# A change to a kernel

A Trainium2 kernel in raw Bass. Each change is traced through the code before it is run; then its result is given, and at the end why.

## The inputs

From the reference program:

~~~python
kernel_name = 'mk_audio_tower_d1_tok_audfeat512_r4_853c15'
~~~

The reference program's inputs, by name, type and shape:

~~~text
x: float32 [8, 64, 1000]
L0_tok_W1: float32 [202, 808]
L0_tok_b1: float32 [808]
L0_tok_W2: float32 [808, 128]
L0_tok_b2: float32 [128]
L0_attn_A: float32 [32, 32]
L0_attn_B: float32 [32, 128]
L0_attn_C: float32 [128, 32]
L0_attn_D: float32 [128]
L0_attn_log_dt: float32 [128]
L0_attn_W_out: float32 [128, 128]
L0_attn_b_out: float32 [128]
L0_ffn_Wuz: float32 [256, 128]
L0_ffn_buz: float32 [256]
L0_ffn_Wwz: float32 [256, 256]
L0_ffn_bwz: float32 [256]
L0_ffn_Wur: float32 [256, 128]
L0_ffn_bur: float32 [256]
L0_ffn_Wwr: float32 [256, 256]
L0_ffn_bwr: float32 [256]
L0_ffn_Wu: float32 [256, 128]
L0_ffn_bu: float32 [256]
L0_ffn_Ww: float32 [256, 256]
L0_ffn_bw: float32 [256]
L0_ffn_Wo: float32 [128, 256]
L0_ffn_bo: float32 [128]
~~~

## The kernel

This version passes the check below. Parts that the changes do not touch are left out, as marked.

~~~python
from contextlib import ExitStack
import concourse.bass as bass
from concourse import mybir
ALU = mybir.AluOpType
ACT = mybir.ActivationFunctionType
F32 = mybir.dt.float32
BF16 = mybir.dt.bfloat16
F16 = mybir.dt.float16
U32 = mybir.dt.uint32
AX = mybir.AxisListType.X
HALF_PI = 1.5707963267948966
# ... lines 12 to 29 stand in the diff
    KP = dft.shape[0]
    PATCH = 2 * KP
    NS = LEN // PATCH
    NF = PATCH // 2 + 1
    T = NC * NS
    NT = T * NB
    HID = W1.shape[1]
    DM = W2.shape[1]
    N = A.shape[0]
    H = Wwz.shape[0]
    KH = H // 128
    CH = 16
    CT = CH * NB
    NCH = T // CH
    MC = -(-HID // 128)
    ML = HID - 128 * (MC - 1)
    NP = 4
    CP = NC // NP
    PT = CP * NS * NB
    HT = PT // 2
    QS = (-(-PT // CT) + 1) // 2, (PT // CT) // 2
    NG = 2 * NP
# ... lines 52 to 54 left out
    with ExitStack() as ctx:
        def sb(name, shape, dt=F32):
            return ctx.enter_context(nc.sbuf_tensor(name, shape, dt))
        def sem(name):
            return ctx.enter_context(nc.semaphore(name))
        x_sb = sb("x_sb", [128, NP, LEN])
        dft_sb = sb("dft_sb", [KP, 2, 2, NF])
        ident = sb("ident", [128, 128])
        ident_bf = sb("ident_bf", [128, 128], BF16)
        patT = sb("patT", [KP, 2, PT])
        magT = sb("magT", [NF, NT])
        angT = sb("angT", [NF, NT])
        absre = sb("absre", [NF, PT])
        imag = sb("imag", [NF, NP, PT])
        absim = sb("absim", [NF, NP, PT])
        neghalf = sb("neghalf", [NF, NP, PT])
        re2 = sb("re2", [NF, PT])
        im2 = sb("im2", [NF, PT])
        power = sb("power", [NF, PT])
        denom = sb("denom", [NF, PT])
        rdenom = sb("rdenom", [NF, PT])
# ... lines 76 to 78 left out
        bias_rows = sb("bias_rows", [32, 128])
        spare = sb("spare", [1, 3])
        biasT = sb("biasT", [128, 32])
        bsum = sb("bsum", [128, 3 * KH])
        gbias = sb("gbias", [128, 3 * KH])
# ... lines 84 to 99 left out
        Wout_sb = sb("Wout_sb", [128, DM])
        WoutT = sb("WoutT", [128, DM])
# ... lines 102 to 105 left out
        A_sb = sb("A_sb", [N, N])
        AT = sb("AT", [N, N])
        B_sb = sb("B_sb", [N, DM])
        dtrow = sb("dtrow", [1, DM])
        dtsum = sb("dtsum", [1, 1])
        dtcol = sb("dtcol", [128, 1])
# ... lines 112 to 117 left out
        eye = sb("eye", [128, N])
        eye2 = sb("eye2", [128, N])
        XY = sb("XY", [128, 2, N])
        Dn = sb("Dn", [128, N])
        AbarT = sb("AbarT", [128, N])
        BbarT = sb("BbarT", [DM, N])
# ... lines 124 to 131 left out
        WuT = sb("WuT", [128, 3 * KH, 128])
# ... lines 133 to 138 left out
        x2 = sb("x2", [128, DM])
        x2T = sb("x2T", [128, CT])
        gin = sb("gin", [128, CH, 3, KH * NB])
# ... lines 142 to 160 left out
        ps = ctx.enter_context(nc.psum_tensor("ps", [128, 8, 512], F32))
        def bank(i, p=128, w=512):
            return ps[0:p, i, 0:w]
# ... lines 164 to 173 left out
        ps_p = bank(2, 128, CT)
        ps_x = [bank(1, 128, CT), ps_p]
        ps_o = bank(7, 128, DM)
        x_in = [sem(f"x_in{g}") for g in range(NP)]
# ... lines 178 to 183 stand in the diff
        pool_passed = sem("pool_passed")
# ... lines 185 to 191 left out
        rden_done = sem("rden_done")
        fold_done = sem("fold_done")
        re_read = sem("re_read")
        im_read = sem("im_read")
        re2_im2 = sem("re2_im2")
        absim_done = sem("absim_done")
        power_done = sem("power_done")
        mag_done = sem("mag_done")
        den_done = sem("den_done")
        tang_done = sem("tang_done")
# ... lines 202 to 204 left out
        su_act = sem("su_act")
        su_dve = sem("su_dve")
        su_pool = sem("su_pool")
        su_pe = sem("su_pe")
        sq_psum = sem("sq_psum")
        b_psum = sem("b_psum")
        c_w_psum = sem("c_w_psum")
        wct_done = sem("wct_done")
        wT_done = sem("wT_done")
# ... lines 214 to 217 left out
        out_read = sem("out_read")
# ... lines 219 to 224 left out
        xT_copied = sem("xT_copied")
        h1b_done = sem("h1b_done")
        y0_psum = sem("y0_psum")
        y0_read = sem("y0_read")
# ... lines 229 to 231 left out
        xy_done = sem("xy_done")
        bar_done = sem("bar_done")
# ... lines 234 to 242 left out
        x2_done = sem("x2_done")
        x2T_psum = sem("x2T_psum")
        x2T_done = sem("x2T_done")
        gx_psum = sem("gx_psum")
        gin_done = sem("gin_done")
        gp_chain = sem("gp_chain")
# ... lines 249 to 267 left out
        res_done = sem("res_done")
# ... lines 269 to 275 stand in the diff
            return s0, s1, slice(128 * s0, 128 * s1)
        def group(n):
            return PT * (n // 2) + (n % 2) * GM, QS[n % 2]
        def msize(m):
            return 128 if m < MC - 1 else ML
        def gate_cols(m):
            return slice(m * NB, (m + 1) * NB)
        HALVES = 2 * NEWTON
        SLOTS, taken = {}, EARLY
        for n in range(NG):
            for m in range(MC):
                for slot in range(2):
                    if taken < HALVES and not (n in (2, 4) and slot == 1 and m in (XT_PIECE, SKIP_PIECE)):
# ... lines 289 to 304 stand in the diff
            return v.tensor_tensor_scan(out=dst, data0=coef[:].rearrange("p s i -> p (s i)"),
                                        data1=addend[:].rearrange("p s i -> p (s i)"), initial=0.0,
                                        op0=ALU.mult, op1=ALU.add)
# ... lines 308 to 331 left out
        def _(pool):
# ... lines 333 to 351 left out
            pool.dma_start(bias_rows[0:MC - 1, :],
                           b1[0:128 * (MC - 1)].rearrange("(m p) -> m p", p=128)).then_inc(rows_in, 16)
            pool.dma_start(bias_rows[MC - 1:MC, 0:ML],
                           b1[128 * (MC - 1):HID].rearrange("(m p) -> m p", m=1)).then_inc(rows_in, 16)
            for i, v in enumerate((bur, buz, bu, bwr, bwz, bw)):
                r = MC + KH * i
                pool.dma_start(bias_rows[r:r + KH, :],
# ... lines 359 to 373 stand in the diff
                pool.wait_ge(wT_done, g + 1)
                pool.tensor_scalar(part[0], src, W_CLAMP, -W_CLAMP, ALU.min, ALU.max).then_inc(wp_done, 1)
                pool.wait_ge(wp_done, 4 * g + 1)
                pool.tensor_tensor(wres[:], src, part[0], ALU.subtract).then_inc(wp_done, 1)
                pool.wait_ge(wp_done, 4 * g + 2)
                pool.tensor_copy(part[1], wres[:]).then_inc(wp_done, 1)
                pool.wait_ge(wp_done, 4 * g + 3)
                pool.tensor_tensor(part[2], wres[:], part[1], ALU.subtract).then_inc(wp_done, 1)
                pool.wait_ge(wp_done, 4 * g + 4)
            def tok_head(n):
                nq = group(n)[1]
                if n:
                    pool.wait_ge(y0_read, n)
                pool.wait_ge(out_read, n + 1)
                for q in range(nq):
                    last = pool.tensor_tensor(h1b[:, q, :], h1[:, q, :], bout_bc[:], ALU.add)
                last.then_inc(h1b_done, 1)
                pool.wait_ge(mv_done, n + 1)
# ... lines 392 to 412 stand in the diff
                src = gin[:, s0:s0 + CH // 2, g, :]
                part = [gparts[:, i, s0:s0 + CH // 2, g, :] for i in range(3)]
                pool.wait_ge(gin_done, 6 * c + 2 * g + 2)
                pool.sem_inc(pool_passed, 1)
                pool.tensor_copy(part[0], src).then_inc(gp_chain, 1)
                pool.wait_ge(gp_chain, base + 1)
# ... lines 419 to 424 left out
            def post(c):
                pool.wait_ge(mv2_done, c + 1)
                pool.sem_inc(pool_passed, 1)
                pool.tensor_scalar(vare2[:], mv2[:, 1:2], EPS, None, ALU.add).then_inc(ve2_done, 1)
                pool.wait_ge(ve2_done, c + 1)
                pool.tensor_tensor(rstd2[:], vare2[:], expo_ln[:, 0:1], ALU.pow).then_inc(rstd2_done, 1)
                pool.tensor_copy(hres[:, bass.ds(c * DM, DM)], h2[:]).then_inc(h2_stored, 1)
# ... lines 432 to 448 left out
            def body(c, first, last, first_store=False):
# ... lines 450 to 461 left out
                if not last:
# ... lines 463 to 472 stand in the diff
                body(c, False, False)
            body(NCH - 1, False, True)
            copy_states(NCH - 1, 1)
            result(NCH - 1, False)
# ... lines 477 to 492 stand in the diff
                if g and h == 0:
                    act.wait_ge(spec_psum, 2 * g)
                a.activation(patT[:, 0, cols], ps_patT(0, g, h)[:, 0:cols.stop - cols.start],
                             ACT.Copy).then_inc(patT0_copied, 1)
            def abs_re(g, h):
                act.wait_ge(spec_psum, 2 * g + h + 1)
                if g and h == 0:
                    act.wait_ge(ang_done, g)
# ... lines 501 to 519 stand in the diff
                a.activation(spare[:, i:i + 1], ones_row[:, 0:1], f)
            def newton(i):
                ps_nt, ps_nx = newton_bank(i)
                if i % 2 == 0:
                    act.wait_ge(nt_psum, i // 2 + 1)
                    a.activation(Dn[0:N, :], ps_nt, ACT.Copy).then_inc(dn_done, 1)
                else:
                    act.wait_ge(nx_psum, i // 2 + 1)
# ... lines 528 to 533 stand in the diff
            load_table(0, ACT.Sqrt)
# ... lines 535 to 538 left out
                abs_im(0, h)
# ... lines 540 to 558 stand in the diff
                a.activation(states[0:N, k * NB:(k + 1) * NB], ps_s[k // (CH // 2)][:, k1 * NB:(k1 + 1) * NB],
                             ACT.Tanh).then_inc(s_done, 1)
            def copy_weights(i):
                act.wait_ge(su_pe, 4 + i)
# ... lines 563 to 568 left out
                else:
# ... lines 570 to 572 left out
                    a.activation(WoT[:].rearrange("p a d -> p (a d)"), ps[:, b, 256:512], ACT.Copy,
                                 scale=1.0 / H_SCALE).then_inc(wT_done, 1)
            def copy_xT(n):
# ... lines 576 to 581 stand in the diff
                if (n, m, slot) in SCANS:
                    k = SCANS[n, m, slot]
                    ssm_tanh(k // CH, k % CH)
            for n in range(NG):
                nt = group(n)[1] * CT
                g = n // 2 + 1
                for m in range(MC):
# ... lines 589 to 592 left out
                    a.activation(hid[0:k, p % 2, 0:nt], ps_hid[p % 2][0:k, 0:nt], ACT.Gelu,
                                 bias=biasT[0:k, m:m + 1]).then_inc(gelu_done, 1)
# ... lines 595 to 611 left out
                    if n % 2 == 1 and g < NP and m == 2:
                        arctangent(g)
                    if n % 2 == 1 and g + 1 < NP and m in (4, 6):
# ... lines 615 to 642 stand in the diff
                    t = CH * c + j
# ... lines 644 to 647 left out
                    if scan_2 and j < CH - 1:
                        ssm_tanh(c + 2, j + 1)
                    if scan_3 and j == CH - 1:
# ... lines 651 to 656 stand in the diff
                        copy_gin(c + 1, j - GATES_AT - 1, False)
                    if out_before and j == LOGIT_AT + 1:
# ... lines 659 to 667 left out
            a.activation(tanh_o[:], logit[:], ACT.Tanh, scale=0.5).then_inc(tanho_done, 1)
# ... lines 669 to 679 stand in the diff
                if g and h == 0:
                    dve.wait_ge(spec_psum, 2 * g)
                v.tensor_scalar(patT[:, 1, cols], ps_patT(1, g, h)[:, 0:cols.stop - cols.start], 0.0, None,
                                ALU.add).then_inc(patT1_copied, 1)
            def read_spectra(g, h):
                cols = slice(h * HT, (h + 1) * HT)
                dve.wait_ge(spec_psum, 2 * g + h + 1)
                v.tensor_scalar(imag[:, g, cols], ps_im(g, h), 0.0, None, ALU.add).then_inc(im_read, 1)
                dve.wait_ge(absre_done, 2 * g + h + 1)
# ... lines 689 to 705 stand in the diff
                                ALU.bitwise_and).then_inc(sign_done, 1)
            def angle(g):
                dve.wait_ge(sign_done, g + 1)
# ... lines 709 to 720 stand in the diff
            dve.wait_ge(bf_ident, 3)
            dve.wait_ge(consts, 14)
            for i, src in enumerate((AT, A_sb)):
                v.scalar_tensor_tensor(out=Mt[:, i, :], in0=src[:], scalar=negdt[0:N, :], in1=eye[0:N, :],
                                       op0=ALU.mult, op1=ALU.add).then_inc(su_dve, 1)
# ... lines 726 to 741 left out
            dve.wait_ge(su_act, 4)
            v.tensor_tensor(bsum[:], biasT[:, MC:MC + 3 * KH], biasT[:, MC + 3 * KH:MC + 6 * KH],
                            ALU.add).then_inc(su_dve, 1)
            dve.wait_ge(su_dve, 12)
            v.tensor_scalar(gbias[:], bsum[:], G_SCALE, None, ALU.mult).then_inc(su_dve, 1)
# ... lines 747 to 762 stand in the diff
                if n:
                    dve.wait_ge(h1b_done, n)
# ... lines 765 to 770 stand in the diff
                last.then_inc(st_done, 1)
                dve.wait_ge(st_done, n + 1)
                for q in range(nq):
                    last = v.bn_aggr(mv[:, q, :], stats[:, q, :])
                last.then_inc(mv_done, 1)
            def norm(n):
                dve.wait_ge(rstd_done, n + 1)
                for q in range(group(n)[1]):
# ... lines 779 to 815 stand in the diff
                    dve.wait_ge(h2_stored, c)
                v.tensor_tensor(h2[:], ps_p, hres[:, bass.ds(c * DM, DM)], ALU.add).then_inc(h2_done, 1)
            def post_stats(c):
                dve.wait_ge(h2_done, c + 1)
                v.bn_stats(stats2[:], h2[:]).then_inc(st2_done, 1)
            def post_aggr(c):
                dve.wait_ge(st2_done, c + 1)
                dve.sem_inc(dve_passed, 1)
                v.bn_aggr(mv2[:], stats2[:]).then_inc(mv2_done, 1)
            def post_norm(c):
# ... lines 826 to 838 stand in the diff
                    h_prev = hseq[:, (j - 1) % CH, :, 1]
                    dve.wait_ge(r_done, t + 1)
                    v.scalar_tensor_tensor(out=rh_hi[:], in0=tanh_r[:], scalar=1.0, in1=h_prev,
                                           op0=ALU.add, op1=ALU.mult).then_inc(rh_hi_done, 1)
# ... lines 843 to 856 left out
                    if not first and j == CH // 2:
                        dve.wait_ge(hchunk_done, 2 * c)
                    scan(v, hseq[:, j].rearrange("p s i -> p (s i)")).then_inc(h_full, 1)
# ... lines 860 to 865 stand in the diff
                        post_stats(c + 1)
# ... lines 867 to 880 left out
        def _(pe):
            mm, tr = nc.tensor.matmul, nc.tensor.transpose
            def transposes(g, h):
                s0, s1, cols = patches(h)
                if h == 0:
                    pe.wait_ge(x_in[g], 16)
                if 2 * g + h > 1:
                    pe.wait_ge(patT0_copied, 2 * g + h)
                    pe.wait_ge(patT1_copied, 2 * g + h)
                for k in range(2):
                    for sg in range(s0, s1):
                        n0 = sg * PATCH + k * KP
                        last = tr(ps_patT(k, g, h)[:, (sg - s0) * 128:(sg - s0 + 1) * 128],
                                  x_sb[:, g, n0:n0 + KP], ident[:])
                last.then_inc(patT_psum, 1)
# ... lines 896 to 926 left out
            pe.wait_ge(su_dve, 2)
            pe.wait_ge(consts, 14)
            mm(bank(3)[:, 0:1], ones_row[:], dtsum[:], start=True, stop=True).then_inc(su_pe, 1)
            spectra(0, 0)
# ... lines 931 to 949 stand in the diff
            def ssm_step(c, k, first=False):
                if not first:
                    pe.wait_ge(s_done, CH * c + k)
                k0, k1 = (k - 1) % CH, k % (CH // 2)
                mm(ps_s[k // (CH // 2)][:, k1 * NB:(k1 + 1) * NB], AbarT[:], states[:, k0 * NB:(k0 + 1) * NB],
                   start=False, stop=(k1 == CH // 2 - 1), skip_group_check=True).then_inc(s_psum, 1)
            def ssm_out(c, first):
                pe.wait_ge(s_done, CH * (c + 1))
# ... lines 958 to 963 stand in the diff
                    pe.wait_ge(gru_in, 16 * 7)
                    pe.wait_ge(re_read, 2 * NP)
                    pe.wait_ge(im_read, 2 * NP)
                if i >= 3:
                    pe.wait_ge(wT_done, i - 2)
                if i < 3:
                    for k in range(KH):
                        for m in range(KH):
                            last = tr(bank(b)[:, k * H + m * 128:k * H + (m + 1) * 128],
                                      wnat[:, i, m, k * 128:(k + 1) * 128], ident[:])
# ... lines 974 to 982 left out
                last.then_inc(su_pe, 1)
            def serial(n, m, slot):
                if (n, m, slot) in SLOTS:
                    i = SLOTS[n, m, slot]
                    if n % 2 and (m, slot) == (0, 0):
                        pe.wait_ge(re_read, min(n + 3, 2 * NP))
                    newton(i)
                if (n, m, slot) in SCANS:
# ... lines 991 to 1001 stand in the diff
                    ssm_step(k // CH, k % CH, k == 0)
            def up(n, m, half):
                t0, nq = group(n)
# ... lines 1005 to 1011 left out
            def down(n, m):
                nq = group(n)[1]
# ... lines 1014 to 1022 left out
                if m == MC - 1:
# ... lines 1024 to 1029 stand in the diff
            def skip(n):
                t0, nq = group(n)
                pe.wait_ge(xT_copied, n + 1)
                for q in range(nq):
                    last = mm(ps_row[:, q * DM:(q + 1) * DM], xlnT[:, t0 + q * CT:t0 + (q + 1) * CT], WDT[:],
                              start=(q == 0), stop=(q == nq - 1), skip_group_check=True)
                last.then_inc(y0_psum, 1)
            pe.wait_ge(su_dve, 15)
            for n in range(NG):
                g = n // 2 + 1
                shared = n % 2 == 0 and n < NG - 2 and n > 0
                if n % 2 == 0:
# ... lines 1042 to 1052 stand in the diff
                        if m == 0 and n:
                            wait_newton(SLOTS[n, 0, 0] - 1)
                        spectra(g, m // 2)
                    if n and m == XT_PIECE:
                        if shared:
                            wait_newton(SLOTS[n, m, 0])
                        transpose_x(n - 1)
                    if n and m == SKIP_PIECE:
# ... lines 1061 to 1066 stand in the diff
                        transpose_weights(WEIGHTS_AT[(n, m + 1) if m < MC - 1 else (n + 1, 0)])
                    if m:
                        down(n, m - 1)
# ... lines 1070 to 1091 stand in the diff
                for i in range(3):
                    mm(ps_gate[g], ident_bf[:], gparts[:, i, j, g, :], start=(i == 0), stop=False,
# ... lines 1094 to 1107 left out
            def output_product(c, k):
                if k == 0:
                    pe.wait_ge(hchunk_done, 2 * c + 2)
                last = mm(ps_o, hchunk[:, k].rearrange("p t b -> p (t b)"), WoT[:, k, :],
# ... lines 1112 to 1133 stand in the diff
                for j in range(CH):
# ... lines 1135 to 1138 left out
                    recur_hi(0, h_hi[:, :, 1])
# ... lines 1140 to 1146 stand in the diff
                    recur_lo(1, h_lo[:]).then_inc(z_psum, 1)
# ... lines 1148 to 1155 left out
                    if post_next or j < CH - 1:
# ... lines 1157 to 1159 left out
                        place_inputs(*nxt, 0)
# ... lines 1161 to 1166 stand in the diff
                        transpose_x2(c + 1)
# ... lines 1168 to 1194 left out
    both = np.stack([cos, sin], axis=1).reshape(2, _PATCH // 2, 2, _PATCH // 2 + 1)
# ... lines 1196 to 1214 left out
~~~

## The check

Each version is built for the chip and then run in the instruction-level simulator with its race detector on. The run must end, and the outputs must be finite and agree with the reference within bounds. A version can fail by a data race, a semaphore race, a deadlock, NaN or inf, wrong values, a read of memory that it has not written, or a refusal by the build. The simulator fills memory that was never written with NaN and refuses most reads of bytes that still belong to an earlier tile.

## Change 1, to the kernel above

~~~diff
--- before.py
+++ after.py
@@ -12,18 +12,19 @@
 TINY = 1e-30
 TINY_POWER = 1e-34
 EPS = 1e-5
-NEWTON = 50
-EARLY = 16
-XT_PIECE, SKIP_PIECE = 3, 5
-SCAN_PIECE = 3
-SCAN_AHEAD = 6
-WEIGHTS_AT = {(5, 2): 0, (5, 3): 1, (5, 5): 2, (6, 1): 3, (6, 2): 4}
-WEIGHT_BANKS = (0, 1, 3, 0, 1)
+NEWTON = 42
+EARLY = 14
+XT_PIECE, SKIP_PIECE = 4, 6
+SCAN_FROM = 5, 3
+WEIGHTS_AT = {(5, 4): 0, (5, 6): 1, (6, 1): 2, (6, 3): 3, (6, 5): 4}
+WEIGHT_BANKS = (1, 2, 1, 2, 1)
+FIRST_GATES = {1: (0, 1), 3: (2, 3), 5: (4, 5)}
 W_SCALE = 2.0 ** 8
 H_SCALE = 2.0 ** 14
 G_SCALE = W_SCALE * H_SCALE
 W_CLAMP = 60000.0
 OUT_AT, NORM_AT, TRANSPOSE_AT, LOGIT_AT, GATES_AT = 2, 4, 5, 6, 7
+LAST_ROWS_AT = 2
 def audio_tower(nc, x, W1, b1, W2, b2, A, Bm, C, D, log_dt, W_out, b_out,
                 Wuz, buz, Wwz, bwz, Wur, bur, Wwr, bwr, Wu, bu, Ww, bw, Wo, bo, dft, out):
     NB, NC, LEN = x.shape
@@ -178,6 +179,8 @@
         dft_in = sem("dft_in")
         tok_in = sem("tok_in")
         rows_in = sem("rows_in")
+        dt_in = sem("dt_in")
+        a_in = sem("a_in")
         ssm_in = sem("ssm_in")
         gru_in = sem("gru_in")
         consts = sem("consts")
@@ -269,7 +272,7 @@
         out_dma = sem("out_dma")
         def tile(t, g):
             return t[:, PT * g:PT * (g + 1)]
-        def half(t, h):
+        def half_of(t, h):
             return t[:, h * HT:(h + 1) * HT]
         def patches(h):
             s0, s1 = (0, S0) if h == 0 else (S0, NS)
@@ -289,16 +292,16 @@
                         SLOTS[n, m, slot] = taken
                         taken += 1
         SCANS, scanned = {}, 0
-        for n in (NG - 2, NG - 1):
+        for n in range(NG):
             for m in range(MC):
                 for slot in range(2):
-                    if (n, m) >= (NG - 2, SCAN_PIECE) and scanned < CH + SCAN_AHEAD:
+                    if (n, m) >= SCAN_FROM and scanned < 2 * CH:
                         SCANS[n, m, slot] = scanned
                         scanned += 1
-        assert taken == HALVES and (NG - 2, SCAN_PIECE - 1, 0) not in SLOTS
+        assert taken == HALVES and scanned == 2 * CH and (SCAN_FROM[0], SCAN_FROM[1] - 1, 0) not in SLOTS
         def newton_bank(i):
             at = [key[0] for key, j in SLOTS.items() if j == i]
-            b = 2 if at and (at[0] % 2 or at[0] >= NG - 2) else 7
+            b = 2 if at and (at[0] % 2) else 7
             return bank(b, N, N), bank(b, N, 2 * N)
         OUT_T = out.rearrange("b t d -> t b d")
         def scan(v, dst):
@@ -359,15 +362,15 @@
                                v.rearrange("(m p) -> m p", p=128)).then_inc(rows_in, 16)
             def tangent(g):
                 for h in range(2):
-                    v = half(absim[:, g, :], h)
+                    v = half_of(absim[:, g, :], h)
                     pool.wait_ge(rden_done, 2 * g + h + 1)
                     pool.wait_ge(absim_done, 2 * g + h + 1)
-                    pool.tensor_tensor(v, v, half(rdenom, h), ALU.mult).then_inc(tang_done, 1)
+                    pool.tensor_tensor(v, v, half_of(rdenom, h), ALU.mult).then_inc(tang_done, 1)
             def fold(g):
                 for h in range(2):
                     pool.wait_ge(atan_done, 2 * g + h + 1)
-                    pool.tensor_tensor(half(neghalf[:, g, :], h), half(absim[:, g, :], h),
-                                       half(neghalf[:, g, :], h), ALU.subtract).then_inc(fold_done, 1)
+                    pool.tensor_tensor(half_of(neghalf[:, g, :], h), half_of(absim[:, g, :], h),
+                                       half_of(neghalf[:, g, :], h), ALU.subtract).then_inc(fold_done, 1)
             def split_weights(g):
                 src = wT[:, g, :]
                 part = [w.rearrange("p k h -> p (k h)") for w in (w_first[:, g], w_rest[:, 0, g], w_rest[:, 1, g])]
@@ -392,21 +395,6 @@
                 pool.tensor_scalar(var_eps[:, 0:nq], mv[:, 0:nq, 1], EPS, None, ALU.add).then_inc(ve_done, 1)
                 pool.wait_ge(ve_done, n + 1)
                 pool.tensor_tensor(rstd[:, 0:nq], var_eps[:, 0:nq], expo_ln[:, 0:nq], ALU.pow).then_inc(rstd_done, 1)
-            tangent(0)
-            fold(0)
-            pool.wait_ge(su_act, 5)
-            for n in range(1, NG):
-                g = (n + 1) // 2
-                if n % 2 and g < NP:
-                    tangent(g)
-                tok_head(n - 1)
-                if n % 2 and g < NP:
-                    fold(g)
-                if n == NG - 2:
-                    split_weights(0)
-                    split_weights(1)
-                if n == NG - 1:
-                    split_weights(2)
             def split(c, half, g):
                 s0 = half * (CH // 2)
                 base = 24 * c + 12 * half + 4 * g
@@ -463,10 +451,26 @@
                     pool.wait_ge(c_psum, CH * c + CH // 2)
                     for g in range(3):
                         split(c + 1, 0, g)
-            post(0)
-            tok_head(NG - 1)
+            tangent(0)
+            fold(0)
+            pool.wait_ge(su_act, 5)
+            for n in range(1, NG):
+                g = (n + 1) // 2
+                if n % 2 and g < NP:
+                    tangent(g)
+                if n == NG - 1:
+                    post(0)
+                tok_head(n - 1)
+                if n % 2 and g < NP:
+                    fold(g)
+                if n == NG - 3:
+                    split_weights(0)
+                if n == NG - 2:
+                    split_weights(1)
+                    split_weights(2)
             for g in range(3):
                 split(0, 0, g)
+            tok_head(NG - 1)
             body(0, True, False)
             body(1, False, False, True)
             with pool.Fori(2, NCH - 1) as c:
@@ -477,16 +481,14 @@
         @block.scalar
         def _(act):
             a = nc.scalar
-            act.dma_start(dtrow[:], log_dt.rearrange("(a d) -> a d", a=1)).then_inc(ssm_in, 16)
-            act.dma_start(A_sb[:], A).then_inc(ssm_in, 16)
+            act.dma_start(dtrow[:], log_dt.rearrange("(a d) -> a d", a=1)).then_inc(dt_in, 16)
+            act.dma_start(A_sb[:], A).then_inc(a_in, 16)
             act.dma_start(B_sb[:], Bm).then_inc(ssm_in, 16)
             act.dma_start(C_sb[:], C).then_inc(ssm_in, 16)
             act.dma_start(Dcol[:], D.rearrange("(d a) -> d a", a=1)).then_inc(ssm_in, 16)
             act.dma_start(Wout_sb[:], W_out).then_inc(ssm_in, 16)
             for i, v in enumerate((b2, b_out, bo)):
                 act.dma_start(vec_rows[:, i, :], v.rearrange("(a d) -> a d", a=1)).then_inc(ssm_in, 16)
-            act.wait_ge(ssm_in, 16 * 9)
-            a.activation(dtrow[:], dtrow[:], ACT.Exp).then_inc(su_act, 1)
             def copy_patches(g, h):
                 cols = patches(h)[2]
                 act.wait_ge(patT_psum, 2 * g + h + 1)
@@ -501,19 +503,19 @@
                 a.activation(absre[:, h * HT:(h + 1) * HT], ps_re(g, h), ACT.Abs).then_inc(absre_done, 1)
             def square_re(g, h):
                 act.wait_ge(absre_done, 2 * g + h + 1)
-                a.activation(half(re2, h), half(absre, h), ACT.Square).then_inc(re2_im2, 1)
+                a.activation(half_of(re2, h), half_of(absre, h), ACT.Square).then_inc(re2_im2, 1)
             def square_im(g, h):
                 act.wait_ge(im_read, 2 * g + h + 1)
-                a.activation(half(im2, h), half(imag[:, g, :], h), ACT.Square).then_inc(re2_im2, 1)
+                a.activation(half_of(im2, h), half_of(imag[:, g, :], h), ACT.Square).then_inc(re2_im2, 1)
             def abs_im(g, h):
-                a.activation(half(absim[:, g, :], h), half(imag[:, g, :], h), ACT.Abs).then_inc(absim_done, 1)
+                a.activation(half_of(absim[:, g, :], h), half_of(imag[:, g, :], h), ACT.Abs).then_inc(absim_done, 1)
             def magnitude(g):
                 for h in range(2):
                     act.wait_ge(power_done, 2 * g + h + 1)
-                    a.activation(half(tile(magT, g), h), half(power, h), ACT.Sqrt).then_inc(mag_done, 1)
+                    a.activation(half_of(tile(magT, g), h), half_of(power, h), ACT.Sqrt).then_inc(mag_done, 1)
             def arctangent(g):
                 for h in range(2):
-                    v = half(absim[:, g, :], h)
+                    v = half_of(absim[:, g, :], h)
                     act.wait_ge(tang_done, 2 * g + h + 1)
                     a.activation(v, v, ACT.Arctan).then_inc(atan_done, 1)
             def load_table(i, f):
@@ -528,6 +530,8 @@
                     a.activation(XY[0:N].rearrange("p a n -> p (a n)"), ps_nx, ACT.Copy).then_inc(xy_done, 1)
             for h in range(2):
                 copy_patches(0, h)
+            act.wait_ge(dt_in, 16)
+            a.activation(dtrow[:], dtrow[:], ACT.Exp).then_inc(su_act, 1)
             act.wait_ge(su_pe, 1)
             a.activation(dtcol[:], bank(3)[:, 0:1], ACT.Copy, scale=1.0 / DM).then_inc(su_act, 1)
             act.wait_ge(consts, 14)
@@ -540,19 +544,20 @@
             magnitude(0)
             load_table(1, ACT.Arctan)
             act.wait_ge(su_pe, 3)
-            a.activation(WoutT[:], bank(1)[:, 0:128], ACT.Copy).then_inc(su_act, 1)
-            a.activation(biasT[:], bank(0)[:, 0:32], ACT.Copy).then_inc(su_act, 1)
+            a.activation(WoutT[:], bank(5)[:, 0:128], ACT.Copy).then_inc(su_act, 1)
+            a.activation(biasT[:], bank(4)[:, 0:32], ACT.Copy).then_inc(su_act, 1)
             a.activation(b2_bc[:], bank(2)[:, 0:DM], ACT.Copy)
             a.activation(bout_bc[:], bank(2)[:, DM:2 * DM], ACT.Copy).then_inc(su_act, 1)
             a.activation(bo_bc[:], bank(2)[:, 2 * DM:3 * DM], ACT.Copy).then_inc(su_act, 1)
             for i in range(EARLY // 2):
                 newton(i)
+            copy_patches(1, 0)
             arctangent(0)
             load_table(2, ACT.Gelu)
             for i in range(EARLY // 2, EARLY):
                 newton(i)
-            for h in range(2):
-                copy_patches(1, h)
+                if i == EARLY // 2:
+                    copy_patches(1, 1)
             def ssm_tanh(c, k):
                 act.wait_ge(s_psum, CH * c + k + 1)
                 k1 = k % (CH // 2)
@@ -576,6 +581,17 @@
                 t0, nq = group(n)
                 act.wait_ge(xT_psum, n + 1)
                 a.activation(xlnT[:, t0:t0 + nq * CT], ps_row[:, 0:nq * CT], ACT.Copy).then_inc(xT_copied, 1)
+            def copy_x2T(c):
+                act.wait_ge(x2T_psum, c + 1)
+                a.activation(x2T[:], ps_p, ACT.Copy).then_inc(x2T_done, 1)
+            def copy_gin(c, i, first):
+                g, m = i // KH, i % KH
+                act.wait_ge(gx_psum, 3 * KH * c + i + 1)
+                if not first and i == 0:
+                    act.wait_ge(gp_chain, 24 * c)
+                a.activation(gin[:, :, g, gate_cols(m)],
+                             ps_x[i % 2].rearrange("p (t b) -> p t b", b=NB),
+                             ACT.Identity, bias=gbias[:, i:i + 1]).then_inc(gin_done, 1)
             def serial(n, m, slot):
                 if (n, m, slot) in SLOTS:
                     newton(SLOTS[n, m, slot])
@@ -615,28 +631,14 @@
                         copy_patches(g + 1, m // 2 - 2)
                     if (n, m) in WEIGHTS_AT:
                         copy_weights(WEIGHTS_AT[n, m])
-                    if n == NG - 2 and m == SCAN_PIECE - 1:
+                    if n == NG - 1 and m == 1:
+                        copy_x2T(0)
+                    if n == NG - 1 and m - 1 in FIRST_GATES:
+                        for i in FIRST_GATES[m - 1]:
+                            copy_gin(0, i, True)
+                    if (n, m + 1) == SCAN_FROM:
                         act.wait_ge(c_w_psum, 1)
                         a.activation(WCT[:], bank(3)[0:N, 0:DM], ACT.Copy).then_inc(wct_done, 1)
-            def copy_x2T(c):
-                act.wait_ge(x2T_psum, c + 1)
-                a.activation(x2T[:], ps_p, ACT.Copy).then_inc(x2T_done, 1)
-            def copy_gin(c, i, first):
-                g, m = i // KH, i % KH
-                act.wait_ge(gx_psum, 3 * KH * c + i + 1)
-                if not first and i == 0:
-                    act.wait_ge(gp_chain, 24 * c)
-                a.activation(gin[:, :, g, gate_cols(m)],
-                             ps_x[i % 2].rearrange("p (t b) -> p t b", b=NB),
-                             ACT.Identity, bias=gbias[:, i:i + 1]).then_inc(gin_done, 1)
-            copy_x2T(0)
-            copy_xT(NG - 1)
-            for i in range(3 * KH):
-                if CH + SCAN_AHEAD + i < 2 * CH:
-                    ssm_tanh(1, SCAN_AHEAD + i)
-                copy_gin(0, i, True)
-            for k in range(SCAN_AHEAD + 3 * KH, CH):
-                ssm_tanh(1, k)
             ssm_tanh(2, 0)
             def body(c, out_before, post_next, scan_2, scan_3):
                 for j in range(CH):
@@ -651,6 +653,8 @@
                         ssm_tanh(c + 3, 0)
                     act.wait_ge(c_psum, t + 1)
                     a.activation(addend[:, :, 0], ps_gate[2], ACT.Tanh, scale=1.0 / G_SCALE).then_inc(c_done, 1)
+                    if not out_before and j == LAST_ROWS_AT + 1:
+                        copy_xT(NG - 1)
                     if post_next and j == TRANSPOSE_AT + 1:
                         copy_x2T(c + 1)
                     if post_next and 0 <= j - GATES_AT - 1 < 3 * KH:
@@ -669,11 +673,6 @@
         @block.vector
         def _(dve):
             v = nc.vector
-            dve.wait_ge(su_act, 1)
-            v.tensor_scalar(dtrow[:], dtrow[:], 1e-4, 1.0, ALU.max, ALU.min).then_inc(su_dve, 1)
-            dve.wait_ge(su_dve, 1)
-            v.reduce_sum(dtsum[:], dtrow[:], AX).then_inc(su_dve, 1)
-            v.transpose(AT[:], A_sb[:]).then_inc(su_dve, 1)
             def copy_patches(g, h):
                 cols = patches(h)[2]
                 dve.wait_ge(patT_psum, 2 * g + h + 1)
@@ -689,17 +688,17 @@
                 v.tensor_scalar(neghalf[:, g, cols], ps_re(g, h), 0.0, HALF_PI, ALU.is_lt, ALU.mult).then_inc(re_read, 1)
             def add_power(g, h):
                 dve.wait_ge(re2_im2, 4 * g + 2 * h + 2)
-                v.scalar_tensor_tensor(out=half(power, h), in0=half(re2, h), scalar=TINY_POWER,
-                                       in1=half(im2, h), op0=ALU.max, op1=ALU.add).then_inc(power_done, 1)
+                v.scalar_tensor_tensor(out=half_of(power, h), in0=half_of(re2, h), scalar=TINY_POWER,
+                                       in1=half_of(im2, h), op0=ALU.max, op1=ALU.add).then_inc(power_done, 1)
             def denominator(g):
                 for h in range(2):
                     dve.wait_ge(mag_done, 2 * g + h + 1)
-                    v.scalar_tensor_tensor(out=half(denom, h), in0=half(absre, h), scalar=TINY,
-                                           in1=half(tile(magT, g), h), op0=ALU.max,
+                    v.scalar_tensor_tensor(out=half_of(denom, h), in0=half_of(absre, h), scalar=TINY,
+                                           in1=half_of(tile(magT, g), h), op0=ALU.max,
                                            op1=ALU.add).then_inc(den_done, 1)
                 for h in range(2):
                     dve.wait_ge(den_done, 2 * g + h + 1)
-                    v.reciprocal(half(rdenom, h), half(denom, h)).then_inc(rden_done, 1)
+                    v.reciprocal(half_of(rdenom, h), half_of(denom, h)).then_inc(rden_done, 1)
             def sign(g):
                 dve.wait_ge(absim_done, 2 * g + 2)
                 v.tensor_scalar(imag[:, g, :].bitcast(U32), imag[:, g, :].bitcast(U32), 0x80000000, None,
@@ -709,12 +708,18 @@
                 for h in range(2):
                     dve.wait_ge(fold_done, 2 * g + h + 1)
                     last = v.scalar_tensor_tensor(
-                        out=half(tile(angT, g), h).bitcast(U32), in0=half(neghalf[:, g, :], h).bitcast(U32),
-                        scalar=0x7fffffff, in1=half(imag[:, g, :], h).bitcast(U32),
+                        out=half_of(tile(angT, g), h).bitcast(U32), in0=half_of(neghalf[:, g, :], h).bitcast(U32),
+                        scalar=0x7fffffff, in1=half_of(imag[:, g, :], h).bitcast(U32),
                         op0=ALU.bitwise_and, op1=ALU.bitwise_or)
                 last.then_inc(ang_done, 1)
             for h in range(2):
                 copy_patches(0, h)
+            dve.wait_ge(su_act, 1)
+            v.tensor_scalar(dtrow[:], dtrow[:], 1e-4, 1.0, ALU.max, ALU.min).then_inc(su_dve, 1)
+            dve.wait_ge(su_dve, 1)
+            v.reduce_sum(dtsum[:], dtrow[:], AX).then_inc(su_dve, 1)
+            dve.wait_ge(a_in, 16)
+            v.transpose(AT[:], A_sb[:]).then_inc(su_dve, 1)
             dve.wait_ge(su_act, 2)
             v.tensor_scalar(negdt[:], dtcol[:], -0.5, None, ALU.mult).then_inc(su_dve, 1)
             dve.wait_ge(su_dve, 4)
@@ -747,16 +752,16 @@
             v.tensor_scalar(WDT[:], WoutT[:], Dcol[:, 0:1], None, ALU.mult).then_inc(su_dve, 1)
             dve.wait_ge(tok_in, 48)
             v.tensor_scalar(W1_sb[:, 1, :], W1_sb[:, 1, :], 2.0, None, ALU.mult).then_inc(su_dve, 1)
+            copy_patches(1, 0)
             angle(0)
-            for h in range(2):
-                copy_patches(1, h)
+            copy_patches(1, 1)
             def residual(n):
                 t0, nq = group(n)
                 dve.wait_ge(y0_psum, n + 1)
                 dve.wait_ge(h1b_done, n + 1)
                 v.tensor_tensor(hres[:, t0:t0 + nq * DM], ps_row[:, 0:nq * DM],
                                 h1b[:, 0:nq, :].rearrange("p q d -> p (q d)"), ALU.add).then_inc(y0_read, 1)
-            def moments(n):
+            def add_rows(n):
                 nq = group(n)[1]
                 dve.wait_ge(out_psum, n + 1)
                 dve.wait_ge(su_act, 5)
@@ -765,6 +770,8 @@
                 for q in range(nq):
                     last = v.tensor_tensor(h1[:, q, :], ps_out[:, q * DM:(q + 1) * DM], b2_bc[:], ALU.add)
                 last.then_inc(out_read, 1)
+            def moments(n):
+                nq = group(n)[1]
                 dve.wait_ge(out_read, n + 1)
                 for q in range(nq):
                     last = v.bn_stats(stats[:, q, :], h1[:, q, :])
@@ -779,37 +786,6 @@
                     last = v.tensor_scalar(xln[:, q, :], h1[:, q, :], mv[:, q, 0:1], rstd[:, q:q + 1],
                                            ALU.subtract, ALU.mult)
                 last.then_inc(xln_done, 1)
-            def discretize():
-                dve.wait_ge(xy_done, NEWTON)
-                v.scalar_tensor_tensor(out=AbarT[0:N, :], in0=XY[0:N, 1, :], scalar=2.0, in1=eye[0:N, :],
-                                       op0=ALU.mult, op1=ALU.subtract).then_inc(bar_done, 1)
-                dve.wait_ge(b_psum, 1)
-                v.tensor_scalar(BbarT[:], bank(2)[:, 0:N], dtcol[:, 0:1], None, ALU.mult).then_inc(bar_done, 1)
-            for n in range(NG):
-                g = n // 2 + 1
-                if n:
-                    moments(n - 1)
-                if n % 2 == 0 and g < NP:
-                    read_spectra(g, 0)
-                if n:
-                    norm(n - 1)
-                if n == NG - 2:
-                    discretize()
-                if n % 2 == 0 and g < NP:
-                    add_power(g, 0)
-                    read_spectra(g, 1)
-                    add_power(g, 1)
-                if n % 2 == 1 and g < NP:
-                    sign(g)
-                    if g + 1 < NP:
-                        copy_patches(g + 1, 0)
-                    angle(g)
-                if n:
-                    residual(n - 1)
-                if n % 2 == 0 and g < NP:
-                    denominator(g)
-                if n % 2 == 1 and g + 1 < NP:
-                    copy_patches(g + 1, 1)
             def post_h2(c, first):
                 dve.wait_ge(p_psum, c + 1)
                 if not first:
@@ -826,13 +802,43 @@
                 dve.wait_ge(rstd2_done, c + 1)
                 v.tensor_scalar(x2[:], h2[:], mv2[:, 0:1], rstd2[:, 0:1], ALU.subtract,
                                 ALU.mult).then_inc(x2_done, 1)
-            post_h2(0, True)
-            post_stats(0)
-            post_aggr(0)
-            moments(NG - 1)
-            post_norm(0)
-            norm(NG - 1)
-            residual(NG - 1)
+            def discretize():
+                dve.wait_ge(xy_done, NEWTON)
+                v.scalar_tensor_tensor(out=AbarT[0:N, :], in0=XY[0:N, 1, :], scalar=2.0, in1=eye[0:N, :],
+                                       op0=ALU.mult, op1=ALU.subtract).then_inc(bar_done, 1)
+                dve.wait_ge(b_psum, 1)
+                v.tensor_scalar(BbarT[:], bank(2)[:, 0:N], dtcol[:, 0:1], None, ALU.mult).then_inc(bar_done, 1)
+            for n in range(NG):
+                g = n // 2 + 1
+                if n == NG - 1:
+                    post_norm(0)
+                if n:
+                    add_rows(n - 1)
+                    moments(n - 1)
+                    norm(n - 1)
+                if n == SCAN_FROM[0]:
+                    discretize()
+                if n % 2 == 0 and g < NP:
+                    read_spectra(g, 0)
+                    add_power(g, 0)
+                    read_spectra(g, 1)
+                    add_power(g, 1)
+                if n % 2 == 1 and g < NP:
+                    sign(g)
+                    if g + 1 < NP:
+                        copy_patches(g + 1, 0)
+                    angle(g)
+                if n:
+                    residual(n - 1)
+                if n == NG - 2:
+                    post_h2(0, True)
+                    post_stats(0)
+                    post_aggr(0)
+                if n % 2 == 0 and g < NP:
+                    denominator(g)
+                if n % 2 == 1 and g + 1 < NP:
+                    copy_patches(g + 1, 1)
+            add_rows(NG - 1)
             def body(c, first, last):
                 for j in range(CH):
                     t = CH * c + j
@@ -860,6 +866,12 @@
                     dve.wait_ge(h_full, t + 1)
                     v.tensor_tensor(h_lo[:], hseq[:, j, :, 1], h_hi[:, :, 1],
                                     ALU.subtract).then_inc(h_lo_done, 1)
+                    if first and j == 0:
+                        moments(NG - 1)
+                    if first and j == LAST_ROWS_AT - 1:
+                        norm(NG - 1)
+                    if first and j == LAST_ROWS_AT + 3:
+                        residual(NG - 1)
                     if not last and j == 0:
                         post_h2(c + 1, False)
                     if not last and j == 1:
@@ -931,19 +943,21 @@
             pe.wait_ge(su_dve, 9)
             mm(bank(5)[0:N, 0:1], ones_sq[:], sqsum[:], start=True, stop=True).then_inc(sq_psum, 1)
             spectra(0, 1)
+            transposes(1, 0)
+            pe.wait_ge(ssm_in, 16 * 7)
             pe.wait_ge(re_read, 1)
             mm(bank(2)[:, 0:3 * DM], ones_row[:], vec_rows[:].rearrange("p a d -> p (a d)"),
                start=True, stop=True).then_inc(su_pe, 1)
             pe.wait_ge(rows_in, 16 * 8)
-            tr(bank(0)[:, 0:32], bias_rows[:], ident[0:32, 0:32])
-            tr(bank(1)[:, 0:128], Wout_sb[:], ident[:]).then_inc(su_pe, 1)
             pe.wait_ge(su_dve, 11)
+            tr(bank(4)[:, 0:32], bias_rows[:], ident[0:32, 0:32])
+            tr(bank(5)[:, 0:128], Wout_sb[:], ident[:]).then_inc(su_pe, 1)
             pe.wait_ge(im_read, 2)
             for i in range(EARLY):
                 newton(i)
+                if i == EARLY // 2:
+                    transposes(1, 1)
             pe.wait_ge(su_act, 6)
-            for h in range(2):
-                transposes(1, h)
             def ssm_input(c, half):
                 mm(ps_s[half], BbarT[:], xlnT[:, bass.ds(c * CT + half * (CT // 2), CT // 2)], start=True,
                    stop=False, skip_group_check=True)
@@ -958,6 +972,17 @@
                 if not first:
                     pe.wait_ge(gin_done, 3 * KH * c)
                 mm(ps_p, states[0:N, :], WCT[:], start=True, stop=True).then_inc(p_psum, 1)
+            def transpose_x2(c):
+                pe.wait_ge(x2_done, c + 1)
+                tr(ps_p, x2[:], ident[:]).then_inc(x2T_psum, 1)
+            def gate_inputs(c, i, first):
+                if i == 0:
+                    pe.wait_ge(x2T_done, c + 1)
+                    if not first:
+                        pe.wait_ge(gin_done, 3 * KH * c)
+                if i >= 2:
+                    pe.wait_ge(gin_done, 3 * KH * c + i - 1)
+                mm(ps_x[i % 2], WuT[:, i, :], x2T[:], start=True, stop=True).then_inc(gx_psum, 1)
             def transpose_weights(i):
                 b = WEIGHT_BANKS[i]
                 if i == 0:
@@ -991,11 +1016,11 @@
                     k = SCANS[n, m, slot]
                     if k == 0:
                         pe.wait_ge(bar_done, 2)
-                        pe.wait_ge(wT_done, 5)
                         pe.wait_ge(wct_done, 1)
                         ssm_input(0, 0)
                         ssm_input(0, 1)
                     if k == CH:
+                        pe.wait_ge(wT_done, 5)
                         ssm_out(0, True)
                         ssm_input(1, 0)
                         ssm_input(1, 1)
@@ -1024,6 +1049,8 @@
                     last.then_inc(out_psum, 1)
             def transpose_x(n):
                 pe.wait_ge(xln_done, n + 1)
+                if n:
+                    pe.wait_ge(y0_read, n)
                 for q in range(group(n)[1]):
                     last = tr(ps_row[:, q * 128:(q + 1) * 128], xln[:, q, :], ident[:])
                 last.then_inc(xT_psum, 1)
@@ -1042,11 +1069,8 @@
                     pe.wait_ge(ang_done, n // 2 + 1)
                 for m in range(MC):
                     up(n, m, 0)
-                    if n and m in (XT_PIECE + 1, SKIP_PIECE + 1):
-                        if m == XT_PIECE + 1:
-                            pe.wait_ge(xT_copied, n)
-                        else:
-                            pe.wait_ge(y0_read, n)
+                    if shared and m == XT_PIECE + 1:
+                        pe.wait_ge(xT_copied, n)
                     serial(n, m, 0)
                     up(n, m, 1)
                     if n % 2 == 0 and g < NP and m in (0, 2):
@@ -1061,6 +1085,11 @@
                         if shared:
                             wait_newton(SLOTS[n, m, 0])
                         skip(n - 1)
+                    if n == NG - 1 and m == 0:
+                        transpose_x2(0)
+                    if n == NG - 1 and m in FIRST_GATES:
+                        for i in FIRST_GATES[m]:
+                            gate_inputs(0, i, True)
                     if n % 2 == 1 and g + 1 < NP and m in (3, 5):
                         transposes(g + 1, (m - 3) // 2)
                     if (n, m + 1) in WEIGHTS_AT or (m == MC - 1 and (n + 1, 0) in WEIGHTS_AT):
@@ -1070,22 +1099,11 @@
                     elif n:
                         down(n - 1, MC - 1)
                     serial(n, m, 1)
-                    if n == NG - 2 and m == SCAN_PIECE - 1:
+                    if (n, m + 1) == SCAN_FROM:
                         pe.wait_ge(xy_done, NEWTON)
                         mm(bank(2)[:, 0:N], B_sb[:], XY[0:N, 1, :], start=True, stop=True).then_inc(b_psum, 1)
                         mm(bank(3)[0:N, 0:DM], C_sb[:], WoutT[:], start=True, stop=True).then_inc(c_w_psum, 1)
             down(NG - 1, MC - 1)
-            def transpose_x2(c):
-                pe.wait_ge(x2_done, c + 1)
-                tr(ps_p, x2[:], ident[:]).then_inc(x2T_psum, 1)
-            def gate_inputs(c, i, first):
-                if i == 0:
-                    pe.wait_ge(x2T_done, c + 1)
-                    if not first:
-                        pe.wait_ge(gin_done, 3 * KH * c)
-                if i >= 2:
-                    pe.wait_ge(gin_done, 3 * KH * c + i - 1)
-                mm(ps_x[i % 2], WuT[:, i, :], x2T[:], start=True, stop=True).then_inc(gx_psum, 1)
             def place_inputs(c, j, g):
                 if j % (CH // 2) == 0:
                     pe.wait_ge(gp_chain, 24 * c + 12 * (j // (CH // 2)) + 4 * g + 4)
@@ -1112,22 +1130,11 @@
                           start=k == 0, stop=k == KH - 1)
                 if k == KH - 1:
                     last.then_inc(o_psum, 1)
-            transpose_x2(0)
-            transpose_x(NG - 1)
-            for i in range(3 * KH):
-                if SCAN_AHEAD + i < CH:
-                    ssm_step(1, SCAN_AHEAD + i)
-                gate_inputs(0, i, True)
-                if i == 1:
-                    skip(NG - 1)
-            for k in range(SCAN_AHEAD + 3 * KH, CH):
-                ssm_step(1, k)
             ssm_out(1, False)
             ssm_input(2, 0)
             ssm_input(2, 1)
             ssm_step(2, 0)
             pe.wait_ge(wp_done, 12)
-            pe.wait_ge(out_read, NG)
             place_inputs(0, 0, 0)
             place_inputs(0, 0, 1)
             def body(c, out_before, post_next, scan_2, scan_3):
@@ -1140,7 +1147,9 @@
                     if not start_of_all:
                         pe.wait_ge(h_lo_done, t)
                     recur_lo(0, h_lo[:]).then_inc(r_psum, 1)
-                    if not start_of_all:
+                    if start_of_all:
+                        pe.wait_ge(out_read, NG)
+                    else:
                         pe.wait_ge(c_done, t)
                     place_inputs(c, j, 2)
                     recur_hi(1, h_hi[:, :, 1])
@@ -1161,6 +1170,10 @@
                         place_inputs(*nxt, 1)
                     if scan_2 and out_before and j == 1:
                         ssm_input(c + 2, 1)
+                    if not out_before and j == LAST_ROWS_AT:
+                        transpose_x(NG - 1)
+                    if not out_before and j == LAST_ROWS_AT + 2:
+                        skip(NG - 1)
                     if out_before and j in (OUT_AT, OUT_AT + 1):
                         output_product(c - 1, j - OUT_AT)
                     if post_next and j == TRANSPOSE_AT:
~~~

### Trace

1. The diff, in order.
 - Constants: `NEWTON` 50 to 42, `EARLY` 16 to 14, `XT_PIECE, SKIP_PIECE` to 4, 6, `SCAN_FROM = 5, 3`, and new weight places and banks.
 - Semaphores: `dt_in` and `a_in` are split from `ssm_in`. `half` becomes `half_of`.
 - `SCANS` covers 32 steps. `newton_bank` gives bank 2 for odd n only.
 - Pool: `post(0)`, the `tok_head` calls and the weight splits move.
 - Act: exp moves after the first patch copies, the bias and `WoutT` copies read banks 4 and 5, and the first gate copies move into the token loop.
 - DVE: `moments` is split into `add_rows` and `moments`, and `discretize` and `post_*` move into the loop.
 - PE: `transposes(1, h)` is earlier, `transpose_x` gains a `y0_read` wait, the loop's `xT_copied`/`y0_read` waits shrink to one under `shared`, and `wT_done, 5` moves from k == 0 to k == CH.

2. Input semaphores. `ssm_in` now gets B, C, D, W_out and three vectors, 7 increments, and PE waits `16 * 7`. `dtrow` is guarded by `dt_in` and `A_sb` by `a_in`. The DVE read of `Dcol` in `WDT` also reads `WoutT`, which Act writes after `su_pe` 3, after PE's `ssm_in` wait. This closes.

3. Do the moved DVE patch copies block the start? They wait for the group 0 transposes. Everything after PE's `wait_ge(su_dve, 2)` in the setup is printed and holds only spectra(0, ·) and group 1 transposes, so the group 0 transposes stand before it. No cycle.

4. Setup interleave. PE runs newton(7), then `transposes(1, 1)`, which needs both copied counts at 3. Act's `copy_patches(1, 0)` precedes `arctangent(0)`, and DVE's precedes `angle(0)`. Act copies (1, 1) after its newton(7). This closes. `su_dve` 11 is reached before DVE's wait on `su_act` 4, so moving it ahead of the transposes is harmless.

5. Slot counts. New: 84 - 14 = 70 slots. With MC = 7, the slots before (5, 2, 0) are 5·14 - 4 + 4 = 70, so the assertion holds exactly. The old constants agree: 100 - 16 = 84 = the slots before (6, 2, 0), 6·14 - 4 + 4. Scans: (5,3)..(5,6) hold k = 0..7, n = 6 holds 8..21, and n = 7 holds 22..31 up to (7, 4, 1). `scanned == 32` closes.

6. Which bank is `ps_row`? Its definition is left out. `ps_x` is 1 and 2. The early Newton bank is 7, and `wait_newton(SLOTS[n, m, 0])` stands before `transpose_x` and `skip` just where even n uses bank 7. The slot after each is also kept empty for n = 2, 4. Those lines only make sense if `ps_row` shares bank 7.

7. Who orders Newton's bank 7 writes after DVE's reads of `ps_row`? The removed lines waited `y0_read, n` at `m == SKIP_PIECE + 1` for every n above 0. What remains is `if shared and m == XT_PIECE + 1: pe.wait_ge(xT_copied, n)` and, in `transpose_x(n)`, `if n: pe.wait_ge(y0_read, n)`.
 - n = 1, m = 4: `transpose_x(0)`, without a `y0_read` wait.
 - n = 1, m = 6: `skip(0)` writes `ps_row` and increments `y0_psum`. Then come `down(1, 5)` and `serial(1, 6, 1)`, a Newton half in bank 2.
 - n = 2: `pe.wait_ge(ang_done, 2)`, `up(2, 0, 0)`, then `serial(2, 0, 0)`, a Newton half in bank 7.

8. Does `ang_done` 2 cover the read? DVE at n = 1 runs `add_rows(0)`, `moments(0)`, `norm(0)`, `sign(1)`, `copy_patches(2, 0)`, `angle(1)`, then `residual(0)`. The read `ps_row[:, 0:nq * DM]` comes after `angle(1)`, so `ang_done` says nothing of it. The increment that does is `y0_read` 1.

9. Can another chain cover it? Newton's handshakes `dn_done` and `xy_done` come from Act, which waits on nothing that DVE does after `residual(0)`. `add_rows(1)` needs `out_psum` 2, from `down(1, 6)`, issued after serial(2, 0, 0). `spectra(2, 0)` comes after it too. The next printed `y0_read` wait is `transpose_x(1)` at (2, 4). So PE may write bank 7 partitions 0..N-1 while DVE reads them. The PSUM page of the Trainium skill says that a TensorE write and a VectorE read on one bank and quadrant at once collide, and that separate engines need a semaphore. The same gap recurs at n = 4. The bodies of `newton` and `up` are left out, but neither is changed by the diff.

10. Within an even n: after `transpose_x` at m = 4, slot 1 is empty and m = 5 waits `xT_copied`. After `skip` at m = 6, slot 1 is empty, n + 1 uses bank 2, and `transpose_x(n)` waits `y0_read, n`. These close; only odd-to-even is open.

11. Weights. Banks (1, 2, 1, 2, 1) reuse a bank after two, while PE waits `wT_done, i - 2` only for i >= 3. Weight 2 is transposed at (6, 0), after `down(5, 5)` has needed a gelu that Act issues after weight 0's copy; ScalarE is strict FIFO. The later two have similar distance. No firm finding.

12. Where is `wT_done, 5` met? k = 16 falls at (6, 4, 0): 8 + 2·4. PE waits there. Weight 4 has key (6, 5), so `transpose_weights(4)` is issued at m = 4 after `up(6, 4, 1)`, behind that wait. Act's `copy_weights(4)` waits `su_pe` 8 from it. `split_weights` waiting `g + 1` fits one increment per weight 0..2. If weight 3 gives one, the count stops at 4 and PE never advances. The increment lines for weight 3 are left out, but a single 512-column bank copy fits them. This would be a hang.

13. First gates. `post_norm(0)` at n = 7 gives `x2_done`; PE's `transpose_x2(0)` is at (7, 0), and gates 0..5 are at m = 1, 3, 5 with Act one piece behind. The final `transpose_x(7)` and `skip(7)` at j = 2 and 4 are matched by `copy_xT` at j = 3 and `residual` at j = 5. This closes.

14. Weighing. Two faults remain: the unordered PE write over DVE's `ps_row` read at n = 2, and the probable hang at n = 6. The race lies four groups earlier and needs no lucky timing for a detector that follows semaphores, so it should be reported first. The hang is the main alternative, should the left-out bank definition differ. The forecast is a data race on PSUM bank 7.

Verdict before the run: it fails with a data race (chance of passing: 5 in 100).

### Result

The version failed with a data race.

~~~text
PsumBankConflict: PSUM bank conflict (core 0): PE WRITE(ps) and the earlier DVE READ(ps) both use PSUM bank 7, partitions 0-31, and nothing orders them: the earlier instruction is DVE instruction #59 and engine PE is only synchronized with DVE instructions through #58.
Prior Instruction I-2049 : DVE TensorTensor wait:S[h1b_done]>=1 out=[dt.float32@hres_set:[[2560, 128], [1, 384]]] in=[dt.float32@ps_set+3584:[[4096, 128], [1, 384]], dt.float32@h1b_set:[[384, 128], [1, 384]]] op=AluOpType.add  update:S[y0_read]++1
Current Instruction I-3470 :  PE Matmult wait:S[xy_done]>=21 out=[dt.float32@ps_set+3584:[[4096, 32], [1, 32]]] in=[dt.float32@eye_set:[[32, 128], [1, 32]], dt.float32@eye2_set:[[32, 128], [1, 32]]] start_tensor_calc=True stop_tensor_calc=False tile_size=(128, 32) tile_position=(0, 0) 
~~~

## Trying a fix

Steps 7 to 9 found it: DVE #59 is `residual(0)`; PE's `xy_done` 21 marks half 42, slot (2, 0, 0). A repair needs `y0_read` n - 1 there, at n = 4 too. Step 12's likely hang is mended alongside: bank 2 needs only weight 3, count 4.

~~~diff
--- before.py
+++ after.py
@@ -1021,5 +1021,5 @@
                         ssm_input(0, 1)
                     if k == CH:
-                        pe.wait_ge(wT_done, 5)
+                        pe.wait_ge(wT_done, 4)
                         ssm_out(0, True)
                         ssm_input(1, 0)
@@ -1070,4 +1070,6 @@
                 for m in range(MC):
                     up(n, m, 0)
+                    if shared and m == 0:
+                        pe.wait_ge(y0_read, n - 1)
                     if shared and m == XT_PIECE + 1:
                         pe.wait_ge(xT_copied, n)
~~~

The new wait puts `residual(n - 2)` before the first bank 7 Newton write at n = 2 and 4; that residual needs nothing PE issues later, so no cycle arises. Count 4 is reached at (6, 3) if each weight increments once, as is likely, before `ssm_out(0, True)` reuses bank 2. Weight 4 stays in bank 1, and `x2T_done` orders its copy before the gates. Left-out increments and the untested later groups remain the risk. Chance of passing: 73 in 100.

The patched version deadlocked.

~~~text
DeadlockException: Deadlock detected!
simulate(): machine quiescent with 25 timeline(s) still parked — deadlock:
  core 0 I-1147: parked on SemWait { wait: SyncWait { sync_type: semaphore, id: 162, ant_name: Some("s_psum"), wait_mode: sem_ge_imm, wait_value: Some(26), wait_reg: None }, receive_overhead_ns: 8 }
  core 0 I-1149: parked on DeviceAcquire { device: Engine { engine: Activation, component: WAIT_STAGE }, role: OTHER, parts: DeviceParts { mask: 65535, mode: 0 } }
  core 0 I-1151: parked on DeviceAcquire { device: Engine { engine: Activation, component: WAIT_STAGE }, role: OTHER, parts: DeviceParts { mask: 65535, mode: 0 } }
  core 0 I-1153: parked on DeviceAcquire { device: Engine { engine: Activation, component: WAIT_STAGE }, role: OTHER, parts: DeviceParts { mask: 65535, mode: 0 } }
[cut]
~~~

### A second try, on top of the first

The bank 7 fault is gone; a deadlock that it hid now shows. The message is cut and names only Activation, waiting for `s_psum` 26. That is `ssm_tanh(1, 9)`, k = 25. From (5, 3), n = 5 and 6 hold k = 0 to 21, so k = 25 is slot (7, 1, 1). PE issues that step after `gate_inputs(0, 0, True)`, which waits for `x2T_done` 1. Act gives it in `copy_x2T(0)`, which the change put at the end of piece 1, likely behind the slot's tanh. Each engine then waits for the other; step 13 missed it. The copy must precede that tanh: at the end of piece 0 it follows `transpose_x2(0)`, which PE issues at (7, 0). The `copy_gin` pairs already stand one piece ahead of the gates that wait for them.

~~~diff
--- before.py
+++ after.py
@@ -632,5 +632,5 @@
                     if (n, m) in WEIGHTS_AT:
                         copy_weights(WEIGHTS_AT[n, m])
-                    if n == NG - 1 and m == 1:
+                    if n == NG - 1 and m == 0:
                         copy_x2T(0)
                     if n == NG - 1 and m - 1 in FIRST_GATES:
~~~

`x2T_psum` 1 needs `post_norm(0)`, which rests on DVE's n = 6 work and Pool's `post(0)`, not on later Act work, so the earlier copy adds no cycle. PE then passes the gates and issues k = 25. The copy still follows weight 4's at (6, 5), so banks 1 and 2 stay ordered. The last group's rows inside `body(0)` have not run yet; their handshakes close on the printed lines, but left-out ones may hide a fault. Chance of passing: 72 in 100.

The patched version passed the check.

The runs confirm both cures: the `y0_read` wait orders bank 7, and the earlier `copy_x2T(0)` breaks the cycle. The printed part of the deadlock message shows only Act's side, and the lines that place Act's tanh calls in its token loop are left out; the cycle is inferred from the printed order and from the pass after that one call was moved. The patched version was not run on a chip. It keeps the change, but PE now waits for `residual(n - 2)` before the first Newton half of n = 2 and n = 4. Lowering `wT_done` to 4 guesses at left-out increments and was not tested alone. "must precede that tanh" is too strong: gates after `serial(7, 1, 1)` would also break the cycle.

## Why change 1 failed

The rule for the race is the PSUM page's in the Trainium skill: a TensorE write and a VectorE read of one bank and quadrant must be separated. In the first kernel, the wait for `y0_read` 1 at (1, 6) protected the write. On a chip, overlap there raises `PSUM_COLLISION` and may corrupt the read; this timing was not run on one.

The second fault has another rule: two in-order engines that hand work both ways must issue their handshakes in compatible orders. In the first kernel `copy_x2T(0)` stood after Act's token loop, ahead of the remaining `ssm_tanh` calls, and PE's gates stood after its own loop, so no gate waited for a copy queued behind a later scan step.

The trace in hindsight. Steps 7 to 9 decided the first failure. Step 1 misreads the diff in one place, without effect on the verdict: `discretize()` was already called in DVE's token loop, at `n == NG - 2`, and its call only moves to `n == SCAN_FROM[0]`.

Step 3's list is incomplete: the same lines also hold the row, bias and Newton matmuls. None of them is a group 0 transpose, so its conclusion stands. The first message settles step 6's inference that `ps_row` lies in bank 7.

Step 12's hang was not run, because the patched version waits for 4 instead of 5. It still rests on the unprinted `wT_done` increments.

Step 13's "This closes" is false. It compared pieces, but not the order of the scan slots inside piece 1, and the second run deadlocked there. Step 14 therefore left this fault out of its weighing.

To carry over. When a change moves or drops a PE wait that followed an evacuation of a shared PSUM bank, find the next PE write to that bank and quadrant under any name, and check that a wait, direct or through another engine, covers the reader's completion. An increment from an earlier instruction on the reader's engine does not. When it moves a handshake into a loop, compare the order inside one iteration on both engines.
